# Zero-operand matmuls on TensorE while the constants load, and an earlier place for the head turn's transposes and copies in the scan layer

A Trainium2 kernel in raw Bass, reviewed for correctness before it was run.

## The reference

~~~python
import numpy as np
import jax
import jax.numpy as jnp
def _softmax(x, axis=-1):
    return jax.nn.softmax(x, axis=axis)
def _gelu(x):
    return jax.nn.gelu(x, approximate=True)
def _silu(x):
    return jax.nn.silu(x)
def _sigmoid(x):
    return jax.nn.sigmoid(x)
def _layernorm(x, axis=-1, eps=1e-05):
    m = jnp.mean(x, axis=axis, keepdims=True)
    v = jnp.var(x, axis=axis, keepdims=True)
    return (x - m) / jnp.sqrt(v + eps)
def _scatter_add(tgt, idx, src, axis=0):
    return tgt.at[idx].add(src)
def _segment_sum(src, seg, n):
    return jax.ops.segment_sum(src, seg, n)
kernel_name = 'mk_macaron_d2_jaxref_r8_dedac5'
def setup_inputs(seed: int=0):
    np.random.seed(seed)
    _w = jnp.asarray
    def _L0_attn_setup():
        import jax, jax.numpy as jnp
        import numpy as np
        B, S, D = (2, 256, 128)
        NH, KVH = (16, 4)
        HD = D // NH
        ROPE_BASE = 10000.0
        def rotate_half(x):
            half = x.shape[-1] // 2
            x1, x2 = (x[..., :half], x[..., half:])
            return jnp.concatenate((-x2, x1), axis=-1)
        def rope_cache(seq_len, head_dim, base, dtype):
            half = head_dim // 2
            inv_freq = 1.0 / base ** (jnp.arange(half, dtype=jnp.float32) / max(1, half))
            t = jnp.arange(seq_len, dtype=jnp.float32)
            freqs = jnp.einsum('i,j->ij', t, inv_freq)
            emb = jnp.concatenate((freqs, freqs), axis=-1)
            cos = jnp.cos(emb)[None, None].astype(dtype)
            sin = jnp.sin(emb)[None, None].astype(dtype)
            return (sin, cos)
        key = jax.random.key(seed)
        ks = jax.random.split(key, 5)
        s = 0.02
        return {'x': jax.random.normal(ks[0], (B, S, D), dtype=jnp.float32), 'Wq': jax.random.normal(ks[1], (D, D), dtype=jnp.float32) * s, 'Wk': jax.random.normal(ks[2], (D, KVH * HD), dtype=jnp.float32) * s, 'Wv': jax.random.normal(ks[3], (D, KVH * HD), dtype=jnp.float32) * s, 'Wo': jax.random.normal(ks[4], (D, D), dtype=jnp.float32) * s}
    _L0_attn_in = _L0_attn_setup()
    def _L0_ffn_setup():
        import jax, jax.numpy as jnp
        import numpy as np
        D_MODEL = 128
        M = 64
        INNER = 16
        key = jax.random.key(seed)
        ks = jax.random.split(key, 9)
        def init(k, shape, fan_in):
            bound = 1.0 / np.sqrt(fan_in)
            return jax.random.uniform(k, shape, jnp.float32, -bound, bound)
        x = jax.random.normal(ks[0], (16, 512, D_MODEL), dtype=jnp.float32)
        Win = init(ks[1], (D_MODEL, M), D_MODEL)
        bin_ = init(ks[2], (M,), D_MODEL)
        W1 = init(ks[3], (M, INNER), 1)
        b1 = init(ks[4], (M, INNER), 1)
        W2 = init(ks[5], (M, INNER), INNER)
        b2 = init(ks[6], (M,), INNER)
        Wout = init(ks[7], (M, D_MODEL), M)
        bout = init(ks[8], (D_MODEL,), M)
        return {'x': x, 'Win': Win, 'bin_': bin_, 'W1': W1, 'b1': b1, 'W2': W2, 'b2': b2, 'Wout': Wout, 'bout': bout}
    _L0_ffn_in = _L0_ffn_setup()
    def _L1_attn_setup():
        import jax, jax.numpy as jnp
        import numpy as np
        B, T, D, P, ALPHA, PR = (4, 512, 128, 64, 4, 64)
        key = jax.random.key(seed)
        ks = jax.random.split(key, 9)
        g = lambda k, shape, scale: jax.random.normal(k, shape, jnp.float32) * scale
        return {'x': jax.random.normal(ks[0], (B, T, D), jnp.float32), 'W_toP': g(ks[1], (D, P), D ** (-0.5)), 'W_U': g(ks[2], (D, P, ALPHA), D ** (-0.5)), 'W_F': g(ks[3], (D, P), D ** (-0.5)), 'W_V': g(ks[4], (P, ALPHA), 1.0), 'W_lam': g(ks[5], (P, PR), P ** (-0.5)), 'B_mat': g(ks[6], (P, PR), P ** (-0.5)), 'C_mat': g(ks[7], (PR, P), PR ** (-0.5)), 'W_fromP': g(ks[8], (P, D), P ** (-0.5))}
    _L1_attn_in = _L1_attn_setup()
    def _L1_ffn_setup():
        import jax, jax.numpy as jnp
        import numpy as np
        NUM_EXPERTS = 8
        EXPERT_CAPACITY = 2.0
        DIM = 128
        HIDDEN_DIM = 512
        key = jax.random.key(seed)
        k_x, k_g, k_w1, k_w2 = jax.random.split(key, 4)
        n, t, d, f, e = (8, 128, DIM, HIDDEN_DIM, NUM_EXPERTS)
        x = jax.random.normal(k_x, (n, t, d), dtype=jnp.float32)
        gate_w = jax.random.normal(k_g, (e, d), dtype=jnp.float32) * 0.02
        w1 = jax.random.normal(k_w1, (e, d, f), dtype=jnp.float32) * 0.02
        w2 = jax.random.normal(k_w2, (e, f, d), dtype=jnp.float32) * 0.02
        return {'x': x, 'gate_w': gate_w, 'w1': w1, 'w2': w2}
    _L1_ffn_in = _L1_ffn_setup()
    _d = {'L0_attn_x': _L0_attn_in['x'], 'L0_attn_Wq': _L0_attn_in['Wq'], 'L0_attn_Wk': _L0_attn_in['Wk'], 'L0_attn_Wv': _L0_attn_in['Wv'], 'L0_attn_Wo': _L0_attn_in['Wo'], 'L0_ffn_Win': _L0_ffn_in['Win'], 'L0_ffn_bin_': _L0_ffn_in['bin_'], 'L0_ffn_W1': _L0_ffn_in['W1'], 'L0_ffn_b1': _L0_ffn_in['b1'], 'L0_ffn_W2': _L0_ffn_in['W2'], 'L0_ffn_b2': _L0_ffn_in['b2'], 'L0_ffn_Wout': _L0_ffn_in['Wout'], 'L0_ffn_bout': _L0_ffn_in['bout'], 'L1_attn_W_toP': _L1_attn_in['W_toP'], 'L1_attn_W_U': _L1_attn_in['W_U'], 'L1_attn_W_F': _L1_attn_in['W_F'], 'L1_attn_W_V': _L1_attn_in['W_V'], 'L1_attn_W_lam': _L1_attn_in['W_lam'], 'L1_attn_B_mat': _L1_attn_in['B_mat'], 'L1_attn_C_mat': _L1_attn_in['C_mat'], 'L1_attn_W_fromP': _L1_attn_in['W_fromP'], 'L1_ffn_gate_w': _L1_ffn_in['gate_w'], 'L1_ffn_w1': _L1_ffn_in['w1'], 'L1_ffn_w2': _L1_ffn_in['w2']}
    _x0 = _d['L0_attn_x']
    _d['L0_attn_x'] = jax.random.normal(jax.random.fold_in(jax.random.key(seed), 1), (16, 512, 128), dtype=_x0.dtype)
    del _x0
    return _d
def reference(L0_attn_x, L0_attn_Wq, L0_attn_Wk, L0_attn_Wv, L0_attn_Wo, L0_ffn_Win, L0_ffn_bin_, L0_ffn_W1, L0_ffn_b1, L0_ffn_W2, L0_ffn_b2, L0_ffn_Wout, L0_ffn_bout, L1_attn_W_toP, L1_attn_W_U, L1_attn_W_F, L1_attn_W_V, L1_attn_W_lam, L1_attn_B_mat, L1_attn_C_mat, L1_attn_W_fromP, L1_ffn_gate_w, L1_ffn_w1, L1_ffn_w2):
    def _L0_attn_ref(x, Wq, Wk, Wv, Wo):
        import jax, jax.numpy as jnp
        import numpy as np
        B, S, D = (2, 256, 128)
        NH, KVH = (16, 4)
        HD = D // NH
        ROPE_BASE = 10000.0
        def rotate_half(x):
            half = x.shape[-1] // 2
            x1, x2 = (x[..., :half], x[..., half:])
            return jnp.concatenate((-x2, x1), axis=-1)
        def rope_cache(seq_len, head_dim, base, dtype):
            half = head_dim // 2
            inv_freq = 1.0 / base ** (jnp.arange(half, dtype=jnp.float32) / max(1, half))
            t = jnp.arange(seq_len, dtype=jnp.float32)
            freqs = jnp.einsum('i,j->ij', t, inv_freq)
            emb = jnp.concatenate((freqs, freqs), axis=-1)
            cos = jnp.cos(emb)[None, None].astype(dtype)
            sin = jnp.sin(emb)[None, None].astype(dtype)
            return (sin, cos)
        bsz, seq_len, _ = x.shape
        scale = HD ** (-0.5)
        q = (x @ Wq).reshape(bsz, seq_len, NH, HD).transpose(0, 2, 1, 3)
        k = (x @ Wk).reshape(bsz, seq_len, KVH, HD).transpose(0, 2, 1, 3)
        v = (x @ Wv).reshape(bsz, seq_len, KVH, HD).transpose(0, 2, 1, 3)
        sin, cos = rope_cache(seq_len, HD, ROPE_BASE, q.dtype)
        q = q * cos + rotate_half(q) * sin
        k = k * cos + rotate_half(k) * sin
        rep = NH // KVH
        k = jnp.repeat(k, rep, axis=1)
        v = jnp.repeat(v, rep, axis=1)
        att = jnp.einsum('bhqd,bhkd->bhqk', q, k) * scale
        causal = jnp.tril(jnp.ones((seq_len, seq_len), dtype=bool))
        att = jnp.where(causal, att, jnp.finfo(att.dtype).min)
        att = jax.nn.softmax(att, axis=-1)
        y = jnp.einsum('bhqk,bhkd->bhqd', att, v)
        y = y.transpose(0, 2, 1, 3).reshape(bsz, seq_len, NH * HD)
        return y @ Wo
    def _L0_ffn_ref(x, Win, bin_, W1, b1, W2, b2, Wout, bout):
        import jax, jax.numpy as jnp
        import numpy as np
        D_MODEL = 128
        M = 64
        INNER = 16
        s = jnp.einsum('btd,dm->btm', x, Win) + bin_
        h = jax.nn.relu(s[..., None] * W1 + b1)
        g = jnp.einsum('btmh,mh->btm', h, W2) + b2
        out = jnp.einsum('btm,md->btd', g, Wout) + bout
        return out
    def _L1_attn_ref(x, W_toP, W_U, W_F, W_V, W_lam, B_mat, C_mat, W_fromP):
        import jax, jax.numpy as jnp
        import numpy as np
        B, T, D, P, ALPHA, PR = (4, 512, 128, 64, 4, 64)
        pre = jnp.einsum('btd,dp->btp', x, W_toP)
        U = jnp.einsum('btd,dpa->btpa', x, W_U)
        Fg = jax.nn.sigmoid(jnp.einsum('btd,dp->btp', x, W_F))
        Y = U * W_V
        t = Y.sum(-1) + pre
        lam = jax.nn.sigmoid(jnp.einsum('btp,pr->btr', Fg, W_lam))
        u_in = jnp.einsum('btp,pr->btr', t, B_mat)
        def step(s, inp):
            l, u = inp
            s = l * s + u
            return (s, s)
        s0 = jnp.zeros((x.shape[0], PR), x.dtype)
        _, s_seq = jax.lax.scan(step, s0, (lam.transpose(1, 0, 2), u_in.transpose(1, 0, 2)))
        s_seq = s_seq.transpose(1, 0, 2)
        t_tilde = t + jnp.einsum('btr,rp->btp', s_seq, C_mat)
        h = jnp.einsum('btp,pd->btd', t_tilde, W_fromP)
        return h
    def _L1_ffn_ref(x, gate_w, w1, w2):
        import jax, jax.numpy as jnp
        import numpy as np
        NUM_EXPERTS = 8
        EXPERT_CAPACITY = 2.0
        DIM = 128
        HIDDEN_DIM = 512
        n, t, d = x.shape
        e = gate_w.shape[0]
        k = int(EXPERT_CAPACITY * t / e)
        scores = jnp.einsum('ntd,ed->nte', x, gate_w)
        probs = jax.nn.softmax(scores, axis=-1)
        g, m = jax.lax.top_k(probs.transpose(0, 2, 1), k)
        batch_idx = jnp.arange(n)[:, None, None]
        xin = x[batch_idx, m]
        h = jnp.einsum('nekd,edf->nekf', xin, w1)
        h = jax.nn.gelu(h, approximate=False)
        h = jnp.einsum('nekf,efd->nekd', h, w2)
        out_tok = g[..., None] * h
        out = jnp.zeros((n, t, d), dtype=x.dtype).at[batch_idx, m].add(out_tok)
        return out
    x = L0_attn_x
    x = x + 0.5 * _L0_ffn_ref(_layernorm(x, axis=-1), L0_ffn_Win, L0_ffn_bin_, L0_ffn_W1, L0_ffn_b1, L0_ffn_W2, L0_ffn_b2, L0_ffn_Wout, L0_ffn_bout)
    x = x + _L0_attn_ref(_layernorm(x, axis=-1), L0_attn_Wq, L0_attn_Wk, L0_attn_Wv, L0_attn_Wo)
    x = x + 0.5 * _L0_ffn_ref(_layernorm(x, axis=-1), L0_ffn_Win, L0_ffn_bin_, L0_ffn_W1, L0_ffn_b1, L0_ffn_W2, L0_ffn_b2, L0_ffn_Wout, L0_ffn_bout)
    x = x + 0.5 * _L1_ffn_ref(_layernorm(x, axis=-1), L1_ffn_gate_w, L1_ffn_w1, L1_ffn_w2)
    x = x + _L1_attn_ref(_layernorm(x, axis=-1), L1_attn_W_toP, L1_attn_W_U, L1_attn_W_F, L1_attn_W_V, L1_attn_W_lam, L1_attn_B_mat, L1_attn_C_mat, L1_attn_W_fromP)
    x = x + 0.5 * _L1_ffn_ref(_layernorm(x, axis=-1), L1_ffn_gate_w, L1_ffn_w1, L1_ffn_w2)
    return x
_drawn_inputs = setup_inputs
def setup_inputs(seed=0):
    import zlib
    import numpy as np
    out = dict(_drawn_inputs(seed))
    spreads = {}
    factors = {'L0_attn_Wq': 8.0,
     'L0_attn_Wk': 8.0,
     'L0_attn_Wv': 5.475,
     'L0_attn_Wo': 5.554,
     'L0_ffn_bin_': 6.747,
     'L1_ffn_gate_w': 8.0,
     'L1_ffn_w1': 8.0,
     'L1_ffn_w2': 8.0}
    for name, (base, spread) in spreads.items():
        noise = np.random.default_rng([zlib.crc32(name.encode()), seed]).standard_normal(out[name].shape)
        drawn = base * np.exp(spread * noise) if base else spread * noise
        out[name] = jnp.asarray(drawn.astype(out[name].dtype))
    for name, factor in factors.items():
        out[name] = (out[name] * factor).astype(out[name].dtype)
    return out
~~~

## The kernel before

This version passed the check below.

Parts that the change does not touch are left out, as marked.

~~~python
from contextlib import ExitStack
import concourse.bass as bass
from concourse import mybir
F32 = mybir.dt.float32
BF16 = mybir.dt.bfloat16
U32 = mybir.dt.uint32
F32R = mybir.dt.float32r
ALU = mybir.AluOpType
ACT = mybir.ActivationFunctionType
AX = mybir.AxisListType
P = 128
NB = 16
T = 512
D = 128
C = T // P
EPS = 1e-5
NH, NKV = 16, 4
HD = D // NH
GH = NH // NKV
SCALE = HD ** -0.5
PARTS = 3
KQ = PARTS * PARTS * HD
KM = KQ + 2
MASKED = -1.0e38
M = 64
INNER = 16
HT = M * INNER // P
HV = {"qkv": 5, "gate": 4}
E = 8
F = 512
FC = F // P
K = 2 * T // E
PR = 64
W = 2
TURNS = NB // W
PACK = [("ident", P), ("win2", P), ("bin2", 1), ("w1p", HT), ("b1p", HT), ("w2p", HT), ("b2p", 1), ("wout2", D), ("pairsum", P),
        ("mhalf", W * C), ("wu", M * 4), ("wtop", M), ("maskf", P), ("gw", E), ("rowbase", 1),
        ("wq", D), ("wqs", D), ("wk", NKV * HD), ("wks", NKV * HD), ("wv", NKV * HD), ("wo", D)]
PACK_LATE = [("cosq", T), ("sinq", T), ("iota", T)]
def load_constants(nc, w, sb, sem, xres, x_in):
    h = {}
    for n, s, d in [
        ("nb1p", [P, HT], F32), ("w2d", [P, HT, M], F32), ("woutz", [P, W, D], F32), ("gbias", [P, len(HV)], F32),
        ("yrow", [P, D], F32), ("cosk", [W * NKV * HD, T], F32), ("sink", [W * NKV * HD, T], F32),
        ("identb", [P, P], BF16), ("maskb", [P, P], BF16),
        ("wtf", [P, P], F32), ("wlam", [P, PR], F32), ("bmat", [PR, PR], F32), ("wcw", [P, D], F32),
    ]:
        h[n] = sb(n, s, d)
    packs = []
    for name, columns in (("pack", PACK), ("pack_late", PACK_LATE)):
        pack, first = sb(name, [P, sum(c for _, c in columns)], F32), 0
        for n, c in columns:
            h[n] = pack[:, first:first + c]
            first += c
        packs.append((pack[:], w[name]))
    with ExitStack() as tmp:
        t = lambda n, s, d: tmp.enter_context(nc.sbuf_tensor(n, s, d))
        wout2, w2p, b2p, pairsum, wu, wtop = (h[n] for n in ("wout2", "w2p", "b2p", "pairsum", "wu", "wtop"))
        b1w2 = t("b1w2", [P, HT], F32)
        csum = t("csum", [P, len(HV)], F32)
        wv4 = t("wv4", [P, M * 4], F32)
        ct = t("ct", [PR, PR], F32)
        cps = tmp.enter_context(nc.psum_tensor("cps", [P, 512], F32))
        small_in = sem("small_in")
        fold, fold_mm, cast = sem("fold"), sem("fold_mm"), sem("cast")
        loads = [
            packs[0], (h["yrow"][:], w["bout"].to_broadcast([P, D])), (wv4[:], w["wv4"].to_broadcast([P, M * 4])),
            (h["wtf"][:, M:P], w["wf"]), (h["wlam"][PR:P, :], w["wlam"]), (h["bmat"][:], w["bmat"]),
            (ct[:], w["ct"]), (h["wcw"][0:PR, :], w["wfromp"]), packs[1], (h["cosk"][:], w["cosk"]), (h["sink"][:], w["sink"]),
        ]
        with nc.Block() as block:
            @block.sync
            def _(sp):
                def load_x(i):
                    sp.dma_start(xres[:, i * W:(i + 1) * W, :].rearrange("p n (c d) -> p n c d", c=C),
                                 w["x"][i * W:(i + 1) * W].rearrange("n (c p) d -> p n c d", p=P)).then_inc(x_in[i], 16)
                load_x(0)
                for dst, src in loads:
                    sp.dma_start(dst, src).then_inc(small_in, 16)
                for i in range(1, TURNS):
                    load_x(i)
                sp.wait_ge(small_in, 16 * len(loads))
            @block.vector
            def _(dve):
                v = nc.vector
                dve.wait_ge(small_in, 16 * len(loads))
                v.tensor_copy(h["identb"][:], h["ident"][:])
                v.tensor_copy(h["maskb"][:], h["maskf"][:])
                v.tensor_scalar(h["nb1p"][:], h["b1p"][:], -1.0, None, ALU.mult)
                for j in range(HT):
                    v.tensor_scalar(h["w2d"][:, j, :], pairsum[:, 0:M], w2p[:, j:j + 1], 0.5, ALU.mult, ALU.mult)
                v.memset(h["woutz"][:], 0.0).then_inc(cast, 1)
                dve.wait_ge(cast, 1)
                for b in range(W):
                    half = slice(b * M, (b + 1) * M)
                    v.tensor_copy(h["woutz"][half, b, :], wout2[half, :])
                v.tensor_scalar(h["yrow"][:], h["yrow"][:], 0.5, None, ALU.mult)
                v.tensor_tensor(b1w2[:], w2p[:], h["b1p"][:], ALU.mult).then_inc(fold, 1)
                dve.wait_ge(fold, 1)
                for x, made in enumerate(HV.values()):
                    part = v.tensor_reduce(csum[:, x:x + 1], b1w2[:, 0:made], AX.X, ALU.add)
                part.then_inc(fold, 1)
                dve.wait_ge(fold, 2)
                v.tensor_tensor(csum[:], csum[:], b2p[:].to_broadcast([P, len(HV)]), ALU.add).then_inc(fold, 1)
                v.tensor_tensor(wu[:], wu[:], wv4[:], ALU.mult).then_inc(fold, 1)
                dve.wait_ge(fold, 4)
                v.tensor_reduce(h["wtf"][:, 0:M], wu[:].rearrange("p (m a) -> p m a", a=4), AX.X, ALU.add).then_inc(fold, 1)
                dve.wait_ge(fold, 5)
                v.tensor_tensor(h["wtf"][:, 0:M], h["wtf"][:, 0:M], wtop[:], ALU.add)
                dve.wait_ge(fold_mm, 2)
                v.tensor_scalar(h["gbias"][:], cps[:, 0:len(HV)], 0.5, None, ALU.mult)
                v.tensor_copy(h["wcw"][PR:P, :], cps[PR:P, 128:256]).then_inc(cast, 1)
                dve.wait_ge(cast, 2)
            @block.tensor
            def _(pe):
                pe.wait_ge(small_in, 16 * len(loads))
                pe.wait_ge(fold, 3)
                pe.matmul(cps[:, 0:len(HV)], pairsum[:], csum[:], start=True, stop=True).then_inc(fold_mm, 1)
                pe.matmul(cps[PR:P, 128:256], ct[:], h["wcw"][0:PR, :], start=True, stop=True).then_inc(fold_mm, 1)
    return h
class Norm:
    def __init__(self, nc, name, sb, sem, h, xres):
        self.nc, self.h, self.xres = nc, h, xres
        self.stats = sb(name + "_stats", [P, W * C, 6], F32)
        self.mv = sb(name + "_mv", [P, W * C, 2], F32)
        self.vare = sb(name + "_vare", [P, W * C], F32)
        self.less = sb(name + "_less", [P, W * C], F32)
        self.rstd = sb(name + "_rstd", [P, W * C], F32)
        self.shift = sb(name + "_shift", [P, W * C], F32)
        self.xhat = [sb(f"{name}_xhat{b}", [P, T], F32) for b in range(W)]
        self.stats_done, self.mv_done = sem(name + "_stats_done"), sem(name + "_mv_done")
        self.var_done, self.rstd_done, self.shift_done = sem(name + "_var_done"), sem(name + "_rstd_done"), sem(name + "_shift_done")
        self.xhat_done = sem(name + "_xhat_done")
        self.dve_turn, self.pool_turn = sem(name + "_dve_turn"), sem(name + "_pool_turn")
    def statistics(self, dve, i):
        dve.sem_inc(self.dve_turn, 1)
        for b in range(W):
            for c in range(C):
                s = self.nc.vector.bn_stats(self.stats[:, b * C + c, :], self.xres[:, i * W + b, c * D:(c + 1) * D])
        s.then_inc(self.stats_done, 1)
    def aggregate(self, dve, i):
        after(dve, self.xhat_done, i * W)
        dve.wait_ge(self.stats_done, i + 1)
        dve.sem_inc(self.dve_turn, 1)
# ... lines 145 to 152 left out
    def root(self, pool, i):
        pool.wait_ge(self.var_done, i + 1)
        pool.sem_inc(self.pool_turn, 1)
        self.nc.gpsimd.tensor_tensor(self.rstd[:], self.vare[:], self.h["mhalf"][:], ALU.pow).then_inc(self.rstd_done, 1)
    def root_and_shift(self, pool, i):
        self.root(pool, i)
        pool.wait_ge(self.rstd_done, i + 1)
        pool.sem_inc(self.pool_turn, 1)
        self.nc.gpsimd.tensor_tensor(self.shift[:], self.less[:], self.rstd[:], ALU.mult).then_inc(self.shift_done, 1)
    def apply_dve(self, dve, i, xhat_used):
        dve.wait_ge(self.rstd_done, i + 1)
        after(dve, xhat_used, i * W)
        dve.sem_inc(self.dve_turn, 1)
        for b in range(W):
            for c in range(C):
                j = b * C + c
                s = self.nc.vector.tensor_scalar(
                    self.xhat[b][:, c * D:(c + 1) * D], self.xres[:, i * W + b, c * D:(c + 1) * D],
                    self.mv[:, j, 0:1], self.rstd[:, j:j + 1], ALU.subtract, ALU.mult)
            s.then_inc(self.xhat_done, 1)
    def apply(self, act, i):
        act.wait_ge(self.shift_done, i + 1)
        for b in range(W):
            for c in range(C):
                j = b * C + c
                s = self.nc.scalar.activation(
                    self.xhat[b][:, c * D:(c + 1) * D], self.xres[:, i * W + b, c * D:(c + 1) * D],
                    ACT.Identity, bias=self.shift[:, j:j + 1], scale=self.rstd[:, j:j + 1])
            s.then_inc(self.xhat_done, 1)
def moments(dve, norm, i):
    norm.statistics(dve, i)
    norm.aggregate(dve, i)
    norm.widen(dve, i)
class Gate:
    def __init__(self, nc, sb, sem, h, probs, bank):
# ... lines 188 to 194 left out
        self.probs_done = sem("probs_done")
    def tensor(self, pe, i, b, xhat_t):
        if b == 0:
            after(pe, self.read, i)
        for c in range(C):
            at = (b * C + c) * E
            mm = pe.matmul(self.bank[:, at:at + E], xhat_t[:, c * P:(c + 1) * P], self.h["gw"][:], start=True, stop=True)
        mm.then_inc(self.scored, 1)
    def keep(self, dve, i):
# ... lines 204 to 209 left out
    def softmax(self, dve):
# ... lines 211 to 221 left out
        dve.wait_ge(self.probs_done, 1)
def transpose_chunks(pe, out, src, ident):
    for c in range(C):
        last = pe.transpose(out[:, c * P:(c + 1) * P], src[:, c * P:(c + 1) * P], ident[:])
    return last
def after(eng, sem, value):
    if not (isinstance(value, int) and value <= 0):
        eng.wait_ge(sem, value)
def is_first(n):
    return isinstance(n, int) and n == 0
def pipeline(eng, turn):
# ... lines 233 to 245 left out
def mlp_layer(nc, sem, h, xres, tail_kind, name, x_in=None, q_dram=None, k_dram=None, v_all=None,
# ... lines 247 to 250 left out
    with ExitStack() as tmp:
        t = lambda n, s, d: tmp.enter_context(nc.sbuf_tensor(f"{name}_{n}", s, d))
        s = lambda n: sem(f"{name}_{n}")
        bank = lambda n: tmp.enter_context(nc.psum_tensor(f"{name}_{n}_ps", [P, T], F32))
# ... lines 255 to 271 left out
        if qkv:
            KR = NKV * HD
            TILES = [(f"q{b}", P) for b in range(W)] + [("k", W * KR)]
            NT = len(TILES)
            OUT = [16] * W + [16 * W * PARTS]
# ... lines 277 to 285 left out
            EARLY, LATE = range(NT), range(NT, NT + 2)
# ... lines 287 to 289 left out
        with nc.Block() as block:
            @block.sync
            def _(sp):
# ... lines 293 to 296 left out
                with sp.Fori(0, TURNS) as i:
# ... lines 298 to 307 left out
                    else:
                        for b in range(W):
                            sp.wait_ge(norm2.xhat_done, i * W + b + 1)
                            sp.dma_start(xn_dram[bass.ds((i * W + b) * T, T), :].rearrange("(c p) d -> p c d", p=P),
                                         norm2.xhat[b][:].rearrange("p (c d) -> p c d", c=C)).then_inc(xn_out[b], 16)
                if qkv:
                    for x in range(NT):
# ... lines 315 to 319 left out
            def _(pe):
# ... lines 321 to 340 left out
                def queries(i, b):
                    for j, wt in enumerate(("wq", "wqs")):
                        if b == 1 and j == 0:
                            after(pe, v_read, i)
                        if b == 0 and j == 0:
                            after(pe, rope_read, i * 2 * NT)
                            pe.wait_ge(x_added, min((i + 2) * W, NB) if isinstance(i, int) else (i + 2) * W)
                        pe.matmul(r_ps[2 * b + j][:], h[wt][:], xhat2_t[b][:], start=True, stop=True).then_inc(rope_full, 1)
                def keys(i):
                    for j, wt in enumerate(("wk", "wks")):
# ... lines 351 to 361 left out
                def turn_second(tail):
                    for b in range(W):
                        pe.wait_ge(norm2.xhat_done, tail * W + b + 1)
                        transpose_chunks(pe, xt2_ps[b], norm2.xhat[b], h["ident"]).then_inc(xt2_full, 1)
                def turn_first(head):
                    for b in range(W):
                        pe.wait_ge(norm1.xhat_done, head * W + b + 1)
                        transpose_chunks(pe, xt_ps[b], norm1.xhat[b], h["ident"]).then_inc(xt_full, 1)
                def project_in(head):
                    for b in range(W):
                        pe.wait_ge(xt_read, head * W + b + 1)
                        pe.matmul(s_ps[b][:], h["win2"][:], xhat_t[b][:], start=True, stop=True).then_inc(s_full, 1)
                def score(tail):
                    pe.wait_ge(xt2_read, tail * W + W)
                    for b in range(W):
                        gate.tensor(pe, tail, b, xhat2_t[b])
                def turn_qkv(ahead, head, middle, tail):
# ... lines 379 to 388 left out
                    if tail is not None:
                        pe.wait_ge(xt2_read, tail * W + W)
                        queries(tail, 0)
                    if head is not None:
# ... lines 393 to 416 left out
            def _(act):
                a = nc.scalar
                def split(tail, steps):
                    for x in steps:
                        if x < NT:
                            r = rot[TILES[x][0]]
                            act.wait_ge(full_done, tail * NT + x + 1)
                            a.activation(r["parts"][:, 0, :], r["a"][:], ACT.Copy).then_inc(p1_done, 1)
                        if 1 <= x <= NT:
                            r = rot[TILES[x - 1][0]]
                            act.wait_ge(r1_done, tail * NT + x)
                            a.activation(r["parts"][:, 1, :], r["b"][:], ACT.Copy).then_inc(p2_done, 1)
                def turn(ahead, head, middle, tail):
                    if middle is not None:
# ... lines 431 to 436 left out
                    if head is not None:
                        for b in range(W):
                            act.wait_ge(xt_full, head * W + b + 1)
                            a.activation(xhat_t[b][:], xt_ps[b][:], ACT.Copy).then_inc(xt_read, 1)
                    if qkv and tail is not None and not is_first(tail):
                        split(tail - 1, LATE)
# ... lines 443 to 462 left out
                def copy_second(tail):
                    for b in range(W):
                        act.wait_ge(xt2_full, tail * W + b + 1)
                        a.activation(xhat2_t[b][:], xt2_ps[b][:], ACT.Copy).then_inc(xt2_read, 1)
                pipeline(act, turn)
                if qkv:
# ... lines 469 to 473 left out
            def _(pool):
# ... lines 475 to 494 left out
                def turn(ahead, head, middle, tail):
                    if head is not None:
                        pool.wait_ge(norm1.xhat_done, (head + 1) * W)
                        pool.sem_inc(bias_turn, 1)
                        for b in range(W):
# ... lines 500 to 517 left out
            def _(dve):
# ... lines 519 to 526 left out
                def rope(i, x):
                    n, rows = TILES[x]
                    after(dve, parts_out[x], i * OUT[x])
                    for j, (dst, tab) in enumerate((("a", "cos"), ("b", "sin"))):
                        dve.wait_ge(rope_full, (i * NT + x) * 2 + j + 1)
                        v.tensor_tensor(rot[n][dst][:], r_ps[(2 * x + j) % 4][0:rows, :], h[tab + n[0]][:], ALU.mult).then_inc(rope_read, 1)
                def turn(ahead, head, middle, tail):
                    if ahead is not None:
# ... lines 535 to 563 left out
LA = 3
X_TILES = [[(0, j, 0)] for j in range(GH)] + [[(1, j, 0), (3, j, 384)] for j in range(GH)] + \
          [[(2, 2 * i, 0), (2, 2 * i + 1, 256)] for i in range(GH // 2)]
NX = len(X_TILES)
S_TILES = [(3, (0, 1), 512), (3, (2, 3), 512), (2, (0, 1), 512), (2, (2, 3), 512), (1, (0, 1, 2, 3), 256), (0, (0, 1, 2, 3), 128)]
NS = len(S_TILES)
S_BEFORE = {0: 0, 2: 1, 3: 2, 5: 3, 7: 4, 8: 5}
NG = NKV // 2
DEN = 2 * HD
WEIGH_AT, ROWS_AT, MISC_AT = 2, 3, 7
def attention(nc, sem, h, xres, q_dram, k_dram, v_all):
    m_dram = nc.dram_tensor("row_max", [2, 2, NH * C, P], BF16, kind="Internal").ap()
    with ExitStack() as tmp:
        t = lambda n, s, d: tmp.enter_context(nc.sbuf_tensor(f"at_{n}", s, d))
        ps = lambda n, s, d: tmp.enter_context(nc.psum_tensor(f"at_{n}_ps", s, d))
# ... lines 579 to 617 left out
        FIRST, LAST = (0, 0, 0), (NB - 1, 1, NB // 2 - 1)
        def use(n, g, rows):
            if is_first(n):
                return LA - 1 + g + (0 if rows else 1)
# ... lines 622 to 624 left out
        with nc.Block() as block:
# ... lines 626 to 658 left out
            def _(pe):
# ... lines 660 to 691 left out
                def max_rows(n, u, r, g, at):
                    pe.wait_ge(s_read, (n * NKV + g + 1) * NS)
                    after(pe, misc_read, at)
                    pe.transpose(misc[0:GH * C, 0:P], negmax[u][:, g * GH:(g + 1) * GH, :].rearrange("p j c -> p (j c)"),
                                 h["ident"][:]).then_inc(misc_full, 1)
                def turn_output(n, p, at):
                    pe.wait_ge(o_copied, n * NG + p + 1)
                    pe.wait_ge(misc_read, at)
                    transpose_chunks(pe, misc, o_t[p], h["ident"]).then_inc(misc_full, 1)
                def turn_normal(at):
                    pe.wait_ge(misc_read, at)
# ... lines 703 to 747 left out
            def _(act):
                a = nc.scalar
                def copy_rows(n, g, at):
                    act.wait_ge(misc_full, at + 1)
                    after(act, m2_done, n * NKV + g - 1)
                    a.activation(m_row[g % 2][:], misc[0:GH * C, 0:P], ACT.Copy).then_inc(misc_read, 1)
                def copy_output(n, p):
                    act.wait_ge(pv_done, n * NKV + (p + 1) * 2)
                    a.activation(o_t[p][:], o_ps[:], ACT.Copy).then_inc(o_copied, 1)
                def copy_normal(at):
                    act.wait_ge(misc_full, at + 1)
                    a.activation(o_nt[:], misc[:], ACT.Copy).then_inc(misc_read, 1)
                def step(n, u, r):
                    for g in range(NKV):
# ... lines 762 to 831 left out
            def _(dve):
                v = nc.vector
                def maxima(n, u, r, g, k):
# ... lines 835 to 837 left out
                    v.tensor_reduce(negmax[u][:, h0:h0 + len(heads), c],
                                    s_ps[k % 2][:, 0:len(heads) * pitch].rearrange("p (j w) -> p j w", w=pitch)[:, :, 0:w],
                                    AX.X, ALU.max, negate=True).then_inc(s_read, 1)
                def normalise(n, p, at):
                    dve.wait_ge(misc_full, at + 1)
# ... lines 843 to 877 left out
def split_weights(nc, block, sb, sem, h, weights):
# ... lines 879 to 888 left out
    def _(act):
        for x, hi, lo, w, into in tiles:
            act.wait_ge(into, 16)
            nc.scalar.activation(hi, x, ACT.Copy).then_inc(hi_done, 1)
    @block.gpsimd
    def _(pool):
        for n, (x, hi, lo, w, into) in enumerate(tiles):
            pool.wait_ge(hi_done, n + 1)
            nc.gpsimd.tensor_tensor(lo, x, hi.bitcast(F32), ALU.subtract).then_inc(lo_done, 1)
        pool.wait_ge(lo_done, len(tiles))
def choose_tokens(nc, sb, sem, h, probs, name, weights=None):
    local = sb(f"{name}_local", [K, NB * E], F32)
    rows = sb(f"{name}_rows", [K, NB * E], U32)
    weight = sb(f"{name}_weight", [K, NB * E], F32)
    with ExitStack() as tmp:
        t = lambda n, s, d: tmp.enter_context(nc.sbuf_tensor(f"{name}_{n}", s, d))
# ... lines 905 to 909 left out
        pps = tmp.enter_context(nc.psum_tensor(f"{name}_pps", [P, T], F32))
        tps = [tmp.enter_context(nc.psum_tensor(f"{name}_tps{j}", [P, P], F32)) for j in range(3)]
        turned, copied, top, indexed, removed, numbers, tables = (
            sem(f"{name}_{n}") for n in ("turned", "copied", "top", "indexed", "removed", "numbers", "tables"))
        with nc.Block() as block:
# ... lines 915 to 926 left out
            def _(dve):
# ... lines 928 to 944 left out
                v.tensor_copy(local[:], tps[0][:]).then_inc(tables, 1)
                v.tensor_copy(rows[:], tps[1][:]).then_inc(tables, 1)
                v.tensor_scalar(weight[:], tps[2][:], 0.5, None, ALU.mult).then_inc(tables, 1)
                dve.wait_ge(tables, 3)
    return local, rows, weight
def experts_layer(nc, sem, h, xres, xn_dram, probs, name, out, weights=None):
    U = 2
    S = E
    TU = NB // U
    HC = FC // 2
    N = U * K
    with ExitStack() as tmp:
        t = lambda n, s, d: tmp.enter_context(nc.sbuf_tensor(f"{name}_{n}", s, d))
        ps = lambda n, s: tmp.enter_context(nc.psum_tensor(f"{name}_{n}_ps", s, F32))
        s = lambda n: sem(f"{name}_{n}")
        two = lambda n, sh, d=F32R: [t(f"{n}{j}", sh, d) for j in range(2)]
        local, rows, weight = choose_tokens(nc, lambda n, sh, d: tmp.enter_context(nc.sbuf_tensor(n, sh, d)), sem, h, probs, name, weights)
# ... lines 962 to 1003 left out
        SUMS_AT = S + 3
        TURN_AT = [SUMS_AT + 2 + u for u in range(U)]
# ... lines 1006 to 1009 left out
        with nc.Block() as block:
            @block.gpsimd
            def _(pool):
                def gather(i):
                    for k in range(S):
                        after(pool, t_full, (i - 1) * S + k + 1)
                        pool.sem_inc(pool_turn, 1)
                        of_turn = rows[:, bass.ds(i * U * E, U * E)].rearrange("p (u e) -> p e u", u=U)
                        nc.gpsimd.tensor_copy(row_c[k][:], of_turn[:, k]).then_inc(rows_done, 1)
                        pool.wait_ge(rows_done, i * S + k + 1)
                        pool.sem_inc(pool_turn, 1)
# ... lines 1021 to 1028 left out
            def _(pe):
# ... lines 1030 to 1045 left out
                def down(i, k, q):
                    after(pe, yt_read, q)
                    pairs = [(h["w2_hi"], hid_hi), (h["w2_hi"], hid_lo), (h["w2_lo"], hid_hi)]
                    for f in range(FC):
                        if f % HC == 0:
                            pe.wait_ge(hl_done, q * 2 + f // HC + 1)
                        for j, (w2, x) in enumerate(pairs):
                            mm = pe.matmul(yt_ps[:], w2[:, k, f * D:(f + 1) * D], x[k % 2][:, f, :], start=(f == 0 and j == 0),
                                           stop=(f == FC - 1 and j == len(pairs) - 1))
                    mm.then_inc(yt_full, 1)
                def transpose_back(i, k, q):
                    pe.wait_ge(yt_read, q + 1)
                    after(pe, yl_done, q)
                    for u in range(U):
                        mm = pe.transpose(y_ps[:, u, :], y_t[k % 2][:, u * K:(u + 1) * K], h["ident"][:])
                    mm.then_inc(y_full, 1)
                def give_back(i, k, q):
# ... lines 1063 to 1066 left out
                    for u in range(U):
                        pe.matmul(acc[u][:], y_hi[k % 2][:, u, :], hot[k % 2][:, u, :], start=(k == 0), stop=False, skip_group_check=True)
                        mm = pe.matmul(acc[u][:], y_lo[k % 2][:, u, :], hot[k % 2][:, u, :], start=False, stop=(k == S - 1),
                                       skip_group_check=True)
                    mm.then_inc(returned, 1)
                def slot(i, k):
                    run(i, k, (0, transpose), (1, up), (2, down), (3, transpose_back), (4, give_back))
                    for u in range(U):
                        turn = turn_at(i, k, TURN_AT[u])
                        if turn is not None:
                            pe.wait_ge(acc_read, turn * U + u + 1)
                            after(pe, x_added, turn * U + u)
                            transpose_chunks(pe, o_ps, acc_sb[u], h["ident"]).then_inc(o_full, 1)
                slots(pe, slot)
            @block.scalar
            def _(act):
                a = nc.scalar
                def split_x(i, k, q):
                    act.wait_ge(t_full, q + 1)
                    a.activation(x_hi[k % 2][:], t_ps[:], ACT.Copy).then_inc(xh_done, 1)
                def gelu(i, k, q):
                    for half in range(2):
# ... lines 1089 to 1092 left out
                def copy_y(i, k, q):
                    act.wait_ge(yt_full, q + 1)
                    a.activation(y_t[k % 2][:], yt_ps[:], ACT.Copy).then_inc(yt_read, 1)
                def weigh(i, k, q):
                    act.wait_ge(y_full, q + 1)
                    act.wait_ge(cols_done, q * 2 + 2)
                    for u in range(U):
                        y = a.activation(y_hi[k % 2][:, u, :], y_ps[:, u, :], ACT.Copy, scale=wgt_c[k % 2][:, u:u + 1])
                    y.then_inc(yh_done, 1)
                def slot(i, k):
                    run(i, k, (0, split_x), (1, gelu), (2, copy_y), (3, weigh))
                    turn = turn_at(i, k, SUMS_AT)
                    if turn is not None:
                        act.wait_ge(returned, turn * S + S)
                        for u in range(U):
                            a.activation(acc_sb[u][:], acc[u][:], ACT.Copy).then_inc(acc_read, 1)
                slots(act, slot)
            @block.vector
            def _(dve):
# ... lines 1112 to 1115 left out
                def split_hid(i, k, q):
                    for half in range(2):
                        chunks = slice(half * HC, (half + 1) * HC)
                        dve.wait_ge(gelu_done, q * 2 + half + 1)
                        v.tensor_tensor(hid_lo[k % 2][:, chunks, :], hid[half][:], whole(hid_hi[k % 2][:, chunks, :]),
# ... lines 1121 to 1152 left out
def scan_layer(nc, sem, h, xres, xn_dram, probs):
    with ExitStack() as tmp:
        t = lambda n, s, d: tmp.enter_context(nc.sbuf_tensor(f"sc_{n}", s, d))
        s = lambda n: sem(f"sc_{n}")
        bank = lambda n: tmp.enter_context(nc.psum_tensor(f"sc_{n}_ps", [P, T], F32))
        norm1, norm2 = Norm(nc, "n1", t, s, h, xres), Norm(nc, "n2", t, s, h, xres)
        xhat_t = [t(f"xhat_t{b}", [P, T], F32) for b in range(W)]
        xhat2_t = [t(f"xhat2_t{b}", [P, T], F32) for b in range(W)]
        ts = [[t(f"ts{u}{b}", [P, T], F32) for b in range(W)] for u in range(2)]
        fg = [t(f"fg{b}", [P, T], F32) for b in range(W)]
        lam = [t(f"lam{b}", [P, T], F32) for b in range(W)]
        xt_ps, tf_ps, y_ps = [[bank(f"{n}{b}") for b in range(W)] for n in ("xt", "tf", "y")]
        gate = Gate(nc, t, s, h, probs, bank("gate"))
        xt_full, xt_read, tf_full, tf_read, u_full, lam_full, lam_done = (
            s("xt_full"), s("xt_read"), s("tf_full"), s("tf_read"), s("u_full"), s("lam_full"), s("lam_done"))
        scanned, y_full, x_added, xt2_full, xt2_read, pe_turn = (
            s("scanned"), s("y_full"), s("x_added"), s("xt2_full"), s("xt2_read"), s("pe_turn"))
        xn_out = [s(f"xn_out{b}") for b in range(W)]
        lo = slice(PR, P)
        with nc.Block() as block:
            @block.sync
            def _(sp):
                with sp.Fori(0, TURNS) as i:
                    for b in range(W):
                        sp.wait_ge(norm2.xhat_done, i * W + b + 1)
                        sp.dma_start(xn_dram[bass.ds((i * W + b) * T, T), :].rearrange("(c p) d -> p c d", p=P),
                                     norm2.xhat[b][:].rearrange("p (c d) -> p c d", c=C)).then_inc(xn_out[b], 16)
                for b in range(W):
                    sp.wait_ge(xn_out[b], 16 * TURNS)
            @block.tensor
            def _(pe):
                def turn(ahead, head, middle, tail):
                    if middle is not None:
                        for b in range(W):
                            pe.wait_ge(tf_read, middle * W + b + 1)
                            after(pe, x_added, (middle - 1) * W + b + 1)
                            pe.sem_inc(pe_turn, 1)
                            pe.matmul(tf_ps[b][lo, :], h["wlam"][lo, :], fg[b][lo, :], start=True, stop=True).then_inc(lam_full, 1)
                            pe.matmul(y_ps[b][lo, :], h["bmat"][:], ts[middle % 2][b][0:PR, :], start=True, stop=True).then_inc(u_full, 1)
                    if head is not None:
                        for b in range(W):
                            pe.wait_ge(norm1.xhat_done, head * W + b + 1)
                            if tail is not None and not is_first(tail):
                                pe.wait_ge(xt2_read, tail * W - W + b + 1)
                            transpose_chunks(pe, xt_ps[b], norm1.xhat[b], h["ident"]).then_inc(xt_full, 1)
                    if head is not None:
                        for b in range(W):
                            pe.wait_ge(xt_read, head * W + b + 1)
                            if middle is not None:
                                pe.wait_ge(lam_done, middle * W + b + 1)
                            pe.matmul(tf_ps[b][:], h["wtf"][:], xhat_t[b][:], start=True, stop=True).then_inc(tf_full, 1)
                    if tail is not None and not is_first(tail):
                        score(tail - 1)
                    if middle is not None:
                        for b in range(W):
                            pe.wait_ge(scanned, middle * W + b + 1)
                            for c in range(C):
                                mm = pe.matmul(y_ps[b][:, c * P:(c + 1) * P], ts[middle % 2][b][:, c * P:(c + 1) * P], h["wcw"][:], start=True, stop=True)
                            mm.then_inc(y_full, 1)
                    if tail is not None:
                        for b in range(W):
                            pe.wait_ge(norm2.xhat_done, tail * W + b + 1)
                            transpose_chunks(pe, xt_ps[b], norm2.xhat[b], h["ident"]).then_inc(xt2_full, 1)
                def score(tail):
                    pe.wait_ge(xt2_read, tail * W + W)
                    for b in range(W):
                        gate.tensor(pe, tail, b, xhat2_t[b])
                unrolled(turn)
                score(TURNS - 1)
            @block.scalar
            def _(act):
                a = nc.scalar
                def turn(ahead, head, middle, tail):
                    if middle is not None:
                        for b in range(W):
                            act.wait_ge(lam_full, middle * W + b + 1)
                            a.activation(lam[b][lo, :], tf_ps[b][lo, :], ACT.Sigmoid).then_inc(lam_done, 1)
                    if head is not None:
                        for b in range(W):
                            act.wait_ge(xt_full, head * W + b + 1)
                            a.activation(xhat_t[b][:], xt_ps[b][:], ACT.Copy).then_inc(xt_read, 1)
                    if tail is not None:
                        for b in range(W):
                            after(act, xn_out[b], tail * 16)
                        norm2.apply(act, tail)
                    if head is not None:
                        for b in range(W):
                            act.wait_ge(tf_full, head * W + b + 1)
                            a.activation(ts[head % 2][b][0:PR, :], tf_ps[b][0:PR, :], ACT.Copy)
                            a.activation(fg[b][lo, :], tf_ps[b][lo, :], ACT.Sigmoid).then_inc(tf_read, 1)
                    if tail is not None:
                        for b in range(W):
                            act.wait_ge(xt2_full, tail * W + b + 1)
                            a.activation(xhat2_t[b][:], xt_ps[b][:], ACT.Copy).then_inc(xt2_read, 1)
                unrolled(turn)
                gate.scalar(act)
            @block.gpsimd
            def _(pool):
                def turn(ahead, head, middle, tail):
                    if tail is not None:
                        norm2.root_and_shift(pool, tail)
                    if ahead is not None:
                        norm1.root(pool, ahead)
                unrolled(turn)
            @block.vector
            def _(dve):
                v = nc.vector
                def turn(ahead, head, middle, tail):
# ... lines 1261 to 1265 left out
                    if ahead is not None:
                        moments(dve, norm1, ahead)
                    if tail is not None and not is_first(tail):
                        gate.keep(dve, tail - 1)
                    if middle is not None:
# ... lines 1271 to 1275 left out
                    if ahead is not None:
                        norm1.apply_dve(dve, ahead, xt_full)
                unrolled(turn)
                gate.keep(dve, TURNS - 1)
                gate.softmax(dve)
def program(nc, w, out):
    with ExitStack() as ctx:
        sb = lambda n, s, d: ctx.enter_context(nc.sbuf_tensor(n, s, d))
        sem = lambda n: ctx.enter_context(nc.semaphore(n))
        dram = lambda n, s, d: nc.dram_tensor(n, s, d, kind="Internal").ap()
# ... lines 1286 to 1293 left out
        def layer(build, *args, **kw):
            sems = []
            def sem(n):
                sems.append(nc.alloc_semaphore(name=n))
# ... lines 1298 to 1309 left out
_OUTS = [((16, 512, 128), 'float32')]
def layouts(i):
# ... lines 1312 to 1340 left out
    w["cosk"], w["sink"] = (np.tile(np.repeat(x, NKV, 0), (W, 1)) for x in (cos, sin))
    at = np.arange(P)
    w["ident"] = np.eye(P, dtype=f32)
    w["pairsum"] = np.tile(np.eye(M, dtype=f32), (2, 2))
    w["mask"] = np.where(at[None, :] > at[:, None], f32(MASKED), f32(0))
# ... lines 1346 to 1352 left out
def kernel(**inputs):
# ... lines 1354 to 1359 left out
    for name, a in layouts(inputs).items():
        arrays[f"in_{name}_dram"] = a
        w[name] = nc.dram_tensor(f"in_{name}_dram", a.shape, _mybir.dt.from_np(a.dtype), kind="ExternalInput").ap()
    outs = [nc.dram_tensor(f"out_{i}_dram", s, _mybir.dt.from_np(_np.dtype(d)), kind="ExternalOutput").ap()
# ... lines 1364 to 1368 left out
~~~

## The change

While the weights are still arriving by DMA, TensorE would sit idle. The change gives it a series of matmuls on a zeroed bf16 tile, in several widths and row groups, into four PSUM banks that nobody reads. In the scan layer, each turn now starts with the head batch's transposes on TensorE and their copies on ScalarE, ahead of the middle batch's lambda and input projections. The head's transposed input is then ready sooner, and the arithmetic does not change.

~~~diff
--- before.py
+++ after.py
@@ -60,8 +60,11 @@
         csum = t("csum", [P, len(HV)], F32)
         wv4 = t("wv4", [P, M * 4], F32)
         ct = t("ct", [PR, PR], F32)
         cps = tmp.enter_context(nc.psum_tensor("cps", [P, 512], F32))
+        zero = t("zero", [P, T], BF16)
+        idle_ps = [tmp.enter_context(nc.psum_tensor(f"idle{j}", [P, T], F32)) for j in range(4)]
+        zeroed = sem("zeroed")
         small_in = sem("small_in")
         fold, fold_mm, cast = sem("fold"), sem("fold_mm"), sem("cast")
         loads = [
             packs[0], (h["yrow"][:], w["bout"].to_broadcast([P, D])), (wv4[:], w["wv4"].to_broadcast([P, M * 4])),
@@ -79,8 +82,11 @@
                     sp.dma_start(dst, src).then_inc(small_in, 16)
                 for i in range(1, TURNS):
                     load_x(i)
                 sp.wait_ge(small_in, 16 * len(loads))
+            @block.gpsimd
+            def _(pool):
+                nc.gpsimd.memset(zero[:], 0.0).then_inc(zeroed, 1)
             @block.vector
             def _(dve):
                 v = nc.vector
                 dve.wait_ge(small_in, 16 * len(loads))
@@ -112,8 +118,14 @@
                 v.tensor_copy(h["wcw"][PR:P, :], cps[PR:P, 128:256]).then_inc(cast, 1)
                 dve.wait_ge(cast, 2)
             @block.tensor
             def _(pe):
+                pe.wait_ge(zeroed, 1)
+                for n in (T, P, M):
+                    for rows in ([slice(0, P)], [slice(0, 50)], [slice(0, 50), slice(M, M + 50)]):
+                        for k in range(8):
+                            at = rows[k % len(rows)]
+                            pe.matmul(idle_ps[k % len(rows) * 2 + k // 2 % 2][:, 0:n], zero[at, 0:P], zero[at, 0:n], start=True, stop=True)
                 pe.wait_ge(small_in, 16 * len(loads))
                 pe.wait_ge(fold, 3)
                 pe.matmul(cps[:, 0:len(HV)], pairsum[:], csum[:], start=True, stop=True).then_inc(fold_mm, 1)
                 pe.matmul(cps[PR:P, 128:256], ct[:], h["wcw"][0:PR, :], start=True, stop=True).then_inc(fold_mm, 1)
@@ -1181,21 +1193,21 @@
                     sp.wait_ge(xn_out[b], 16 * TURNS)
             @block.tensor
             def _(pe):
                 def turn(ahead, head, middle, tail):
+                    if head is not None:
+                        for b in range(W):
+                            pe.wait_ge(norm1.xhat_done, head * W + b + 1)
+                            if tail is not None and not is_first(tail):
+                                pe.wait_ge(xt2_read, tail * W - W + b + 1)
+                            transpose_chunks(pe, xt_ps[b], norm1.xhat[b], h["ident"]).then_inc(xt_full, 1)
                     if middle is not None:
                         for b in range(W):
                             pe.wait_ge(tf_read, middle * W + b + 1)
                             after(pe, x_added, (middle - 1) * W + b + 1)
                             pe.sem_inc(pe_turn, 1)
                             pe.matmul(tf_ps[b][lo, :], h["wlam"][lo, :], fg[b][lo, :], start=True, stop=True).then_inc(lam_full, 1)
                             pe.matmul(y_ps[b][lo, :], h["bmat"][:], ts[middle % 2][b][0:PR, :], start=True, stop=True).then_inc(u_full, 1)
-                    if head is not None:
-                        for b in range(W):
-                            pe.wait_ge(norm1.xhat_done, head * W + b + 1)
-                            if tail is not None and not is_first(tail):
-                                pe.wait_ge(xt2_read, tail * W - W + b + 1)
-                            transpose_chunks(pe, xt_ps[b], norm1.xhat[b], h["ident"]).then_inc(xt_full, 1)
                     if head is not None:
                         for b in range(W):
                             pe.wait_ge(xt_read, head * W + b + 1)
                             if middle is not None:
@@ -1222,16 +1234,16 @@
             @block.scalar
             def _(act):
                 a = nc.scalar
                 def turn(ahead, head, middle, tail):
+                    if head is not None:
+                        for b in range(W):
+                            act.wait_ge(xt_full, head * W + b + 1)
+                            a.activation(xhat_t[b][:], xt_ps[b][:], ACT.Copy).then_inc(xt_read, 1)
                     if middle is not None:
                         for b in range(W):
                             act.wait_ge(lam_full, middle * W + b + 1)
                             a.activation(lam[b][lo, :], tf_ps[b][lo, :], ACT.Sigmoid).then_inc(lam_done, 1)
-                    if head is not None:
-                        for b in range(W):
-                            act.wait_ge(xt_full, head * W + b + 1)
-                            a.activation(xhat_t[b][:], xt_ps[b][:], ACT.Copy).then_inc(xt_read, 1)
                     if tail is not None:
                         for b in range(W):
                             after(act, xn_out[b], tail * 16)
                         norm2.apply(act, tail)
~~~

## The check

The check is the build for the chip, then a run in the instruction-level simulator with its race detector on. The run must end, and the outputs must be finite and agree with the reference within bounds. The ways it can end:

A. it passes
B. a data race: two accesses to the same memory (SBUF, PSUM or DRAM) that nothing orders, a PSUM bank conflict among them
C. a semaphore race: a wait that different increments can meet, or an increment or clear that is not ordered with a wait and can change what the wait sees
D. deadlock or hang: instructions wait on each other for ever, whether the build finds the cycle, the simulator stops, or the run times out
E. NaN or inf turns up in an output or on the way
F. wrong values: finite, but they differ from the reference by more than the check allows
G. a read of memory that was never written or still holds another tile's data, or an access out of bounds
H. the build refuses the kernel: no space, an operand or instruction that the hardware rules do not allow, or a check of the builder such as low-precision accumulation
I. the chip stops the program with an error

## The review, before the run

**Idle matmuls: data.** GpSimd writes all of `zero` with one memset that increments `zeroed`. TensorE waits `pe.wait_ge(zeroed, 1)` before its first read, so nothing unwritten is read. All four `idle_ps` tensors are write-only, so their values cannot reach an output.

**Idle matmuls: banks.** The index parses as `(k % len(rows)) * 2 + (k // 2) % 2`.
- With one row set it gives 0,0,1,1,0,0,1,1.
- With two row sets, rows 0–49 use banks 0 and 1, and rows 64–113 use banks 2 and 3.
- The Trainium skill's PSUM page says that different row tiles must not write one bank at the same time. These two never share one.
- The full-array matmuls use banks 0 and 1 but overlap the rows of the 0–49 tile, so they cannot run beside it.
- The old code already issued a 128-row and then a 64-row matmul into `cps` with no wait between them.

**Idle matmuls: legality.** 50 rows from partition 0 or 64 fit a 64-row tile. Both operands use the same `at`. The output is at most 512 fp32, which is one bank, and every matmul is a closed group. PSUM holds `cps` plus four, five banks of eight. SBUF gains 1 KiB per partition, released with `tmp`.

**Idle matmuls: reuse after the block.** The last `cps` matmul follows them on TensorE and increments `fold_mm`. VectorE waits for 2 on it. Matmuls complete in order (TensorE page), so the zero tile and idle banks are finished with before later layers take the space.

**Scan: `xt_ps`.** The head transposes no longer follow the waits on `tf_read` and `x_added`, so their own guards must suffice.
- The earlier head's copy was awaited by `pe.wait_ge(xt_read, head * W + b + 1)` in the previous turn.
- The previous tail's copy is awaited by `pe.wait_ge(xt2_read, tail * W - W + b + 1)`.
- In the first turns there is no previous tail, and the first guard covers it.

**Scan: `xhat_t`.** ScalarE now overwrites it at the start of the turn. Its last reader is the previous head's `tf` matmul. ScalarE waited on that matmul's `tf_full` in the previous turn.

**Scan: `tf_ps`, `y_ps`, `lam`, `fg`.**
- The middle matmuls keep `tf_read` and `x_added`.
- The head's `tf` matmul still waits for both `xt_read` and `lam_done`.
- The `lam` write still follows `lam_full`, which follows the previous turn's scan through `x_added`.
- The `fg` write comes after the same turn's `lam_full` wait.

**Scan: `ts`.** ScalarE refills `ts[head % 2]` after `tf_full(head)`. On TensorE that follows the y matmuls of head − 2 from the previous turn.

**Deadlock, the place of least trust.** In turn k TensorE first needs `norm1.xhat_done(head)`, which is VectorE's last work of turn k−1. It also needs `xt2_read(tail-1)`, which is ScalarE's last work of turn k−1. Neither needs a turn-k matmul.

ScalarE then waits for `xt_full` and next `lam_full`, the same order in which TensorE produces them. TensorE's `tf` matmuls wait for `xt_read` and `lam_done`, also in ScalarE's order. `scanned` needs `lam_done` and `u_full`, both of which come earlier in TensorE's order. `apply_dve` waits for `xt_full` up to `ahead * W`, which this turn's first step supplies. No cycle closes. Changing only one of the two engines would also have to be checked, but both moved together.

**Counts.** Each semaphore has the same increments per turn: two each of `xt_full`, `xt_read`, `lam_full`, `u_full` and `lam_done`, so eight turns give 16. `zeroed` has one increment and one wait. No increment moves to another engine.

**Numerics.** Operands and accumulation groups of the real matmuls are unchanged.

What remains open is the omitted scan body on VectorE and a builder rule on 50-row tiles. The shown semaphores and the old version's pass constrain the first.

Chances: A 92%, B 3%, C 1%, D 1%, E 0.5%, F 0.5%, G 0.5%, H 1%, I 0.5%.

Forecast: A

## The result

The version passed the check. It also gave the right result on a Trainium2 chip.

## An earlier try

An earlier version of this change failed with a data race:

~~~text
PsumBankConflict: PSUM bank conflict (core 0): PE WRITE(idle1) and the earlier PE WRITE(idle1) both use PSUM bank 2, partitions 0-31, and nothing orders them: the earlier instruction is PE instruction #14 and engine PE is only synchronized with PE instructions through #0. PSUM collision: two Tensor Engine matmuls from different row tiles (stationary operands at SBUF partitions 0 and 64, tiling mode 64x128) write the same PSUM bank quadrant (partitions 0-127 and 0-127) without ordering. The PE array runs different row tiles of one tiling mode concurrently; on trn2 this is NRT error 1004 (PSUM_COLLISION) at 4 or more fp32 columns per matmul and silently wrong sums at 1-2 columns. Order the two with a semaphore wait, or put them on different banks. (neuron-cc's scheduler fences such pairs, in a pass concourse does not run; Tile serializes the accesses to each PSUM bank.)
Prior Instruction I-125 :  PE Matmult out=[dt.float32@idle1_set:[[512, 128], [1, 512]]] in=[dt.bfloat16@zero_set:[[512, 50], [1, 512]], dt.bfloat16@zero_set:[[512, 50], [1, 128]]] start_tensor_calc=True stop_tensor_calc=True tile_size=(64, 128) tile_position=(0, 0) 
[cut]
~~~

From that version to this one:

~~~diff
--- before.py
+++ after.py
@@ -118,19 +118,19 @@
                 v.tensor_copy(h["wcw"][PR:P, :], cps[PR:P, 128:256]).then_inc(cast, 1)
                 dve.wait_ge(cast, 2)
             @block.tensor
             def _(pe):
                 pe.wait_ge(zeroed, 1)
                 for n in (T, P, M):
                     for rows in ([slice(0, P)], [slice(0, 50)], [slice(0, 50), slice(M, M + 50)]):
                         for k in range(8):
                             at = rows[k % len(rows)]
-                            pe.matmul(idle_ps[k % 4][:, 0:n], zero[at, 0:P], zero[at, 0:n], start=True, stop=True)
+                            pe.matmul(idle_ps[k % len(rows) * 2 + k // 2 % 2][:, 0:n], zero[at, 0:P], zero[at, 0:n], start=True, stop=True)
                 pe.wait_ge(small_in, 16 * len(loads))
                 pe.wait_ge(fold, 3)
                 pe.matmul(cps[:, 0:len(HV)], pairsum[:], csum[:], start=True, stop=True).then_inc(fold_mm, 1)
                 pe.matmul(cps[PR:P, 128:256], ct[:], h["wcw"][0:PR, :], start=True, stop=True).then_inc(fold_mm, 1)
     return h
 class Norm:
     def __init__(self, nc, name, sb, sem, h, xres):
         self.nc, self.h, self.xres = nc, h, xres
         self.stats = sb(name + "_stats", [P, W * C, 6], F32)
~~~

## Which parts matter

Each of these was run through the same check:

- the change without its part at lines 116 to 116 (from `pe.wait_ge(small_in, 16 * len(loads))`) of the kernel before: passed the check
- the change without its part at lines 1185 to 1185 (from `if middle is not None:`) of the kernel before: deadlocked ("DeadlockException: Deadlock detected! / simulate(): machine quiescent with 25 timeline(s) still parked — deadlock: /   core 0 I-11068: parked on DeviceAcquire { device: Engine { engine: PE, component: WAIT_STAGE }, role: OTHER, parts: DeviceParts { mask: 65535, mode: 0 } }")
- the change without its part at lines 1226 to 1233 (from `if middle is not None:`) of the kernel before: passed the check

## Why

**Idle matmuls and their banks.** This is the riskiest place, and the earlier try decides it. That version wrote `idle_ps[k % 4]`.

- In the two-slice list, the parity of `k` kept the tiles apart: rows 0–49 took banks 0 and 2, and rows 64–113 took banks 1 and 3.
- The one-slice list `[slice(0, 50)]` ran just before it and went through all four banks.
- The next list's `k = 1` matmul then wrote `idle1` from rows 64–113 behind a rows 0–49 matmul on `idle1`, with nothing ordering them.

The tool names that pair: "stationary operands at SBUF partitions 0 and 64, tiling mode 64x128". It calls the earlier one "PE instruction #14". Counting eight full-array matmuls and then six more gives the one-slice list's `k = 5`, and 5 % 4 is 1. This assumes that the first matmul is #1 and each matmul counts as one. The printed width of 512 agrees with `n = T`.

The present index is `k % len(rows) * 2 + k // 2 % 2`. With one slice the first term is 0, so only `idle0` and `idle1` are used. With two slices, rows 0–49 use those same two banks and rows 64–113 use `idle2` and `idle3`. The rule holds over all three lists and all three widths: the upper row tile alone writes `idle2` and `idle3`. The two row tiles need no semaphore between them, because they have no bank in common.

The full-array matmuls do share `idle0` and `idle1` with the lower tile. The tool's rule concerns row tiles "of one tiling mode", and this sharing passed.

The zero tile is covered by `pe.wait_ge(zeroed, 1)` behind the memset's `.then_inc(zeroed, 1)`. The change without the idle matmuls also passed, so nothing else depends on them.

**The move in the scan layer.** The head's transposes carry their own guards, and those moved with them.

- `pe.wait_ge(xt2_read, tail * W - W + b + 1)` keeps them from overwriting `xt_ps[b]` before ScalarE has copied the previous tail. By the printed waits, losing this line in the move would leave a TensorE write unordered with a ScalarE read of one bank (not run).
- The previous head's copy was already awaited by `pe.wait_ge(xt_read, head * W + b + 1)` one turn earlier.
- On ScalarE, `xhat_t[b]` is rewritten only after the previous turn waited for `tf_full`, which the last reader of `xhat_t[b]` increments.

**The deadlocked run.** The part at line 1185 is the inserted block. As the line numbers read, leaving it out keeps the deletion further down, so TensorE has no head transposes at all. The order in code is then as follows.

- TensorE's first head step is `pe.wait_ge(xt_read, head * W + b + 1)`, ahead of its `tf` matmul.
- ScalarE's first head step is `act.wait_ge(xt_full, head * W + b + 1)`, ahead of the copy that increments `xt_read`.

TensorE waits for ScalarE's copy. ScalarE waits for an `xt_full` increment that no instruction makes any more. The run shows that the block is needed; it says nothing about where it must stand.

**Order between the engines.** The change without ScalarE's part (lines 1226 to 1233) passed. TensorE may therefore transpose first while ScalarE still does `lam` first. The reverse pairing was not run.

**Not settled.** No run shows a gain in speed. The bodies of `unrolled` and of VectorE's middle step are not printed, so the stage offsets are inferred from the shown waits.

## On a chip

A simulator pass leaves open how row tiles really overlap on the array. The Trainium skill's page "PSUM — Partial Sum Buffer" records writes from different row tiles of one tiling mode into one bank and quadrant as error 1004 at four or more fp32 columns, or as silently wrong sums at one or two. The chip run gave the right result, but nothing shown reads the `idle_ps` tensors, so that result says nothing of their contents, and nothing shown gives the speed.

## The review in hindsight

The review was right. The deciding step was parsing the index as `(k % len(rows)) * 2 + (k // 2) % 2` and listing banks for both kinds of row list. "These two never share one" therefore covers one list following another. That is exactly where the earlier try failed, since its two-slice list was clean taken by itself.

Two smaller points remain. The review headed deadlock "the place of least trust", although its own chances put a data race (3%) above a deadlock (1%), and the earlier try's slip was in the bank index.

It also left "Changing only one of the two engines would also have to be checked" without working it out, which its forecast did not need, since both engines moved. The printed waits allow one direction to be traced. With TensorE transposing first and ScalarE doing `lam` first, `xt_full` and `lam_full` are both incremented before TensorE waits for either answer. That variant passed.

## What to carry to other kernels

When matmuls use different row ranges of the array, list the PSUM banks each row tile writes over the whole instruction stream, including the loop just before. A mapping that is clean within one loop can still collide with an earlier loop's unordered writes. When a block is moved within an engine's order, check that its own waits move with it and still cover the last reader of everything it overwrites. When a run leaves out half of a move, first work out whether the block is misplaced or missing.
